# A change to a kernel

A Trainium2 kernel in Tile. Each change is traced through the code before it is run; then its result is given, and at the end why.

## The inputs

The reference program's inputs, by name, type and shape:

~~~text
x: float32 [2708, 128]
adj: float32 [2708, 2708]
L0_gnn_W: float32 [128, 128]
L1_gnn_msg_w: float32 [128, 256]
L1_gnn_msg_b: float32 [128]
L1_gnn_upd_w: float32 [128, 256]
L1_gnn_upd_b: float32 [128]
L1_gnn_ln_w: float32 [128]
L1_gnn_ln_b: float32 [128]
~~~

## The kernel

This version passes the check below.

~~~python
from contextlib import ExitStack
import numpy as np
import concourse.bass as bass
import concourse.tile as tile
from concourse import mybir
from concourse.masks import make_identity
from concourse._compat import with_exitstack
F32 = mybir.dt.float32
U32 = mybir.dt.uint32
BF16 = mybir.dt.bfloat16
I32 = mybir.dt.int32
AF = mybir.ActivationFunctionType
OP = mybir.AluOpType
AX = mybir.AxisListType
P = 128
BALL_EPS = 1e-5
MIN_NORM = 1e-15
DEN_EPS = 1e-10
LN_EPS = 1e-5
MAGIC = 1597463007.0
FAR = 6.103033
BREAKS = (11, 18)
CHUNKS = [(0, 10), (10, 17), (17, 22)]
GROUPS = [(0, 8), (8, 6), (14, 4), (18, 2), (20, 2)]
EARLY = 8
FETCH = 14
SPLIT, BITS = 10, 16
RING = 7
def group_of(b):
    if b == 0:
        return [
            [(0, 1, 8), (1, 2, 8)],
            [(2, 4, 8), (4, 6, 4), (6, 8, 4)],
            [(8, 10, 4), (10, 12, 4), (12, 14, 4), (14, 16, 4)],
            [(16, 19, 4), (19, 22, 4)],
        ]
    s = [4, 2, 2, 1] if b == 1 else [2, 1, 1, 1] if b < 9 else [1] * 4
    return [[(0, 4, s[0]), (4, 10, s[1]), (10, 16, s[2]), (16, 22, s[3])]]
TILES = [6, 6, 5, 3, 8, 7, 5, 5, 4, 4, 4, 4, 4, 3, 3, 4, 3, 3, 3, 3, 3, 3, 3, 2, 1]
LATE = [0, 0, 4, 3, 3, 3, 2, 2, 2, 2, 2, 2, 2, 1, 2, 2, 2, 2, 2, 2, 2, 2, 2, 1, 1]
SPAN = 8192.0
def lists():
    out, t, c = [], 0, 0
    for b in range(22):
        for groups in group_of(b):
            n, late = TILES[len(out)], LATE[len(out)]
            wa = 8 * sum(g[2] for g in groups if g[0] < SPLIT)
            wb = 8 * sum(g[2] for g in groups if g[0] >= SPLIT)
            wa, wb = wa + 8 * (wa > 0), wb + 8 * (wb > 0)
            out.append((b, groups, c, wa, wb, t, n, late))
            t += n
            c += wa + wb
    return out, t, c
@with_exitstack
def hyperbolic_then_message_kernel(
    ctx: ExitStack,
    tc: tile.TileContext,
    adj: bass.AP,
    adj_t: bass.AP,
    x_nm: bass.AP,
    x_t: bass.AP,
    pack: bass.AP,
    table: bass.AP,
    out: bass.AP,
):
    nc = tc.nc
    N, D = adj.shape[0], P
    assert N % 2 == 0
    NB = (N + P - 1) // P
    NP = NB * P
    rows = [min(P, N - b * P) for b in range(NB)]
    full = NB if rows[-1] == P else NB - 1
    LISTS, NT, NC = lists()
    CMAX = max(v[3] + v[4] for v in LISTS)
    NL = len(LISTS)
    TMAX = max(TILES)
    const = ctx.enter_context(tc.tile_pool(name="const", bufs=1))
    big = ctx.enter_context(tc.tile_pool(name="big", bufs=1))
    sc = ctx.enter_context(tc.tile_pool(name="sc", bufs=1))
    ps = ctx.enter_context(tc.tile_pool(name="ps", bufs=2, space=bass.MemoryType.PSUM))
    pk = const.tile([P, pack.shape[1]], F32, name="pk")
    nc.scalar.dma_start(pk, pack)
    w0_sb, wT, rowvec, o = pk[:, :D], pk[:, D : 5 * D].rearrange("p (i d) -> p i d", d=D), {}, 5 * D
    for name in ("ub", "lw", "lb", "mbr"):
        rowvec[name] = pk[:, o : o + D]
        o += D
    mb, dg = pk[:, o : o + 1], pk[:, o + 1 : o + 1 + NB]
    xT = big.tile([P, NP], F32, name="xT")
    x_sb = big.tile([P, NB, D], F32, name="x_sb")
    for q, (to, of) in enumerate(((xT, x_t), (x_sb.rearrange("p b d -> p (b d)"), x_nm))):
        for h in range(2):
            s = slice(h * NP // 2, (h + 1) * NP // 2)
            nc.sync.dma_start(to[:, s], of[:, s])
    ident = const.tile([P, P], F32, name="ident")
    make_identity(nc, ident)
    ones = const.tile([P, P], F32, name="ones")
    nc.gpsimd.memset(ones, 1.0)
    nhalf = const.tile([P, 1], F32, name="nhalf")
    nc.gpsimd.memset(nhalf, -0.5)
    ones_b = const.tile([P, P], BF16, name="ones_b")
    nc.gpsimd.memset(ones_b, 1.0)
    tri = const.tile([P, P], BF16, name="tri")
    nc.gpsimd.affine_select(
        tri, ones_b, pattern=[[1, P]], compare_op=OP.is_gt, fill=0.0, base=0, channel_multiplier=-1
    )
    loose = dict(allow_small_or_imprecise_dtypes=True)
    iota = const.tile([P, TMAX * P], F32, name="iota")
    nc.gpsimd.iota(iota, pattern=[[1, TMAX * P]], base=0, channel_multiplier=0, **loose)
    iotaN = const.tile([P, P], F32, name="iotaN")
    nc.gpsimd.tensor_scalar(iotaN, iota[:, :P], float(N), 1.0, op0=OP.mult, op1=OP.add)
    nc.gpsimd.tensor_scalar_add(iota, iota, 0.5)
    place = const.tile([P, TMAX], F32, name="place")
    nc.gpsimd.iota(place, pattern=[[P, TMAX]], base=1, channel_multiplier=1, **loose)
    nc.gpsimd.tensor_scalar(place, place, SPAN, float(BITS * P), op0=OP.mult, op1=OP.add)
    zs = []
    for i in range(2):
        z = const.tile([P, CMAX + 1], F32, name=f"z{i}")
        nc.gpsimd.iota(z[:, 0:1], pattern=[[0, 1]], base=0, channel_multiplier=1, **loose)
        nc.gpsimd.tensor_scalar(z[:, 0:1], z[:, 0:1], float(N), 1.0, op0=OP.mult, op1=OP.add)
        zs.append(z)
    key = const.tile([P, BITS], I32, name="key")
    nc.gpsimd.iota(key, pattern=[[-1, BITS]], base=127 + 23, channel_multiplier=0)
    nc.vector.tensor_scalar(key, key, 23, None, op0=OP.logical_shift_left)
    kd = const.tile([P, BITS, P], BF16, name="kd")
    nc.gpsimd.affine_select(
        kd,
        key.bitcast(F32).unsqueeze(2).to_broadcast([P, BITS, P]),
        pattern=[[0, BITS], [-1, P]],
        compare_op=OP.is_equal,
        fill=0.0,
        base=0,
        channel_multiplier=1,
    )
    mrow = const.tile([1, 4, P], BF16, name="mrow")
    nc.gpsimd.iota(mrow, pattern=[[0, 4], [-1, P]], base=P, channel_multiplier=0, **loose)
    R = big.tile([P, NT, P], F32, name="R")
    J = const.tile([P, NT], U32, name="J")
    V = const.tile([P, NT], F32, name="V")
    rid = const.tile([P, NT], F32, name="rid")
    top = const.tile([P, NC], F32, name="top")
    limit = const.tile([P, NT], F32, name="limit")
    nc.gpsimd.memset(limit, N - 1.0)
    for _, _, _, wa, wb, t0, n, late in LISTS:
        if n > late:
            nc.gpsimd.memset(limit[:, t0 : t0 + n - late], SPLIT * P - 1.0)
    deg = const.tile([P, NL, 3], F32, name="deg")
    nc.gpsimd.memset(deg, 0.0)
    oe = const.tile([P, NL, 2], F32, name="oe")
    signs = const.tile([P, NB], F32, name="signs")
    poss = const.tile([P, NL], F32, name="poss")
    cap = const.tile([P, NL], F32, name="cap")
    least = const.tile([P, NL], F32, name="least")
    for l, (_, _, _, wa, wb, _, n, late) in enumerate(LISTS):
        nc.gpsimd.memset(cap[:, l : l + 1], float(n * P))
        nc.gpsimd.memset(least[:, l : l + 1], float((n - late) * P if wa and wb else 0))
    of_block = {b: [l for l, v in enumerate(LISTS) if v[0] == b] for b in range(NB)}
    def gather(o, src, at):
        nc.gpsimd.indirect_dma_start(
            out=o, out_offset=None, in_=src, in_offset=bass.IndirectOffsetOnAxis(ap=at, axis=0)
        )
    mx = big.tile([P, NB, D], F32, name="mx")
    y = big.tile([P, NB, D + 2], F32, name="y")
    nom = big.tile([P, NB, D + 2], F32, name="nom")
    def bank(name, bufs=2):
        return ps.tile([P, 512], F32, name=name, bufs=bufs)
    def flat(t):
        return t.rearrange("p b d -> p (b d)")
    def wide(t, n):
        return t.unsqueeze(1).to_broadcast([P, n, D])
    count = [0]
    def cols(n):
        count[0] += 1
        return sc.tile([P, NB], F32, name=f"c{count[0]}")[:, :n]
    def rsqrt(v, n, pool=None):
        if pool is None:
            h, t, o = cols(n).bitcast(I32), cols(n), cols(n)
        else:
            h = pool.tile([P, n], I32, name="rh")
            t = pool.tile([P, n], F32, name="rt")
            o = pool.tile([P, n], F32, name="ro")
        nc.vector.tensor_scalar(h, v.bitcast(I32), 1, None, op0=OP.arith_shift_right)
        nc.vector.tensor_scalar(o.bitcast(I32), h, -1.0, MAGIC, op0=OP.mult, op1=OP.add)
        for _ in range(3):
            nc.vector.tensor_mul(t, o, o)
            nc.vector.scalar_tensor_tensor(t, t, -0.5, v, op0=OP.mult, op1=OP.mult)
            nc.vector.scalar_tensor_tensor(o, t, 1.5, o, op0=OP.add, op1=OP.mult)
        return o
    def root(ss, n):
        a, o = cols(n), cols(n)
        nc.vector.tensor_scalar_max(a, ss, MIN_NORM * MIN_NORM)
        q = rsqrt(a, n)
        nc.vector.tensor_mul(o, a, q)
        return o, q
    def artanh(v, n):
        z, zz, p, a, b = (cols(n) for _ in range(5))
        nc.vector.tensor_scalar_min(z, v, 1.0 - BALL_EPS)
        nc.vector.tensor_scalar(a, z, -1.0, 1.0, op0=OP.mult, op1=OP.add)
        nc.vector.reciprocal(a, a)
        nc.vector.scalar_tensor_tensor(b, z, 1.0, a, op0=OP.add, op1=OP.mult)
        nc.scalar.activation(b, b, AF.Ln)
        nc.vector.tensor_mul(zz, z, z)
        nc.vector.tensor_scalar_mul(p, zz, 1.0 / 15)
        for k in (13, 11, 9, 7, 5, 3):
            nc.vector.scalar_tensor_tensor(p, p, 1.0 / k, zz, op0=OP.add, op1=OP.mult)
        nc.vector.scalar_tensor_tensor(p, p, 1.0, z, op0=OP.add, op1=OP.mult)
        nc.vector.scalar_tensor_tensor(p, z, 0.25, p, op0=OP.is_lt, op1=OP.mult)
        nc.vector.scalar_tensor_tensor(a, z, 0.25, b, op0=OP.is_ge, op1=OP.mult)
        nc.vector.scalar_tensor_tensor(p, a, 0.5, p, op0=OP.mult, op1=OP.add)
        return p
    def touch(func, after):
        nc.scalar.activation(cols(1), after[:, 0:1], func)
    stream = ctx.enter_context(tc.tile_pool(name="stream", bufs=2))
    small = ctx.enter_context(tc.tile_pool(name="small", bufs=2))
    edge = ctx.enter_context(tc.tile_pool(name="edge", bufs=2))
    fin = ctx.enter_context(tc.tile_pool(name="fin", bufs=2))
    ss_x, ss_m = cols(NB), cols(NB)
    touch(AF.Ln, ones)
    quads = [(g, min(4, NB - g)) for g in range(0, NB, 4)]
    for g, n in quads:
        mp = bank("kx")
        for k in range(n):
            s = slice((g + k) * P, (g + k + 1) * P)
            nc.tensor.matmul(mp[:, k * P : (k + 1) * P], lhsT=xT[:, s], rhs=w0_sb, start=True, stop=True)
        setup = nc.scalar.copy(flat(mx[:, g : g + n, :]), mp[:, : n * P])
        t = small.tile([P, 4, D], F32, name="work", bufs=3)
        nc.vector.tensor_mul(t[:, :n, :], mx[:, g : g + n, :], mx[:, g : g + n, :])
        nc.vector.tensor_reduce(ss_m[:, g : g + n], t[:, :n, :], axis=AX.X, op=OP.add)
    for b in range(NB):
        t = small.tile([P, D], F32, name="junk")
        setup = nc.scalar.activation(t, x_sb[:, b, :], AF.Square, accum_out=ss_x[:, b : b + 1])
    xn, xq = root(ss_x, NB)
    ax = artanh(xn, NB)
    nc.vector.tensor_mul(ax, ax, xq)
    touch(AF.Tanh, ax)
    mxn, mxq = root(ss_m, NB)
    a, th, u, v, c = (cols(NB) for _ in range(5))
    nc.vector.tensor_mul(a, ax, mxn)
    nc.scalar.activation(u, a, AF.Exp, scale=-2.0)
    nc.scalar.activation(th, a, AF.Tanh)
    nc.vector.tensor_scalar_add(v, u, 1.0)
    nc.vector.reciprocal(v, v)
    nc.vector.tensor_mul(v, v, v)
    nc.vector.scalar_tensor_tensor(v, u, 4.0, v, op0=OP.mult, op1=OP.mult)
    nc.vector.tensor_scalar_max(v, v, BALL_EPS)
    nc.vector.reciprocal(v, v)
    nc.vector.tensor_mul(c, th, mxq)
    nc.vector.scalar_tensor_tensor(c, v, 2.0, c, op0=OP.mult, op1=OP.mult)
    nc.vector.memset(y[:, :, D + 1 : D + 2], 1.0)
    nc.vector.tensor_scalar(y[:, :, D], v, 2.0, -1.0, op0=OP.mult, op1=OP.add)
    for g, n in quads:
        nc.vector.tensor_mul(
            y[:, g : g + n, :D], mx[:, g : g + n, :], c[:, g : g + n].unsqueeze(2).to_broadcast([P, n, D])
        )
    ss, ssp = (sc.tile([P, NB], F32, name=name) for name in ("ss", "ssp"))
    products = []
    def layer0(b):
        aT = stream.tile([P, NB, P], F32, name="aT")
        nc.sync.dma_start(aT, adj_t[b])
        sgn = stream.tile([P, NB, P], BF16, name="sgn", bufs=1)
        nc.scalar.activation(sgn, aT, AF.Sign, accum_out=signs[:, b : b + 1])
        op = bank("mp", 3)
        for j in range(NB):
            if j in BREAKS:
                yield
            p = nc.tensor.matmul(
                op[:, : D + 2], lhsT=aT[:, j, :], rhs=y[:, j, :], start=(j == 0), stop=(j == NB - 1)
            )
        products.append(p)
        nc.vector.scalar_tensor_tensor(
            nom[:, b, :], y[:, b, :], dg[:, b : b + 1], op[:, : D + 2], op0=OP.mult, op1=OP.add
        )
        v, t = nom[:, b, :D], small.tile([P, D], F32, name="junk")
        nc.scalar.activation(t, v, AF.Square, accum_out=ss[:, b : b + 1])
        t = small.tile([P, D], F32, name="junk_p", bufs=1)
        nc.vector.scalar_tensor_tensor(
            t, v, 0.0, v, op0=OP.max, op1=OP.mult, accum_out=ssp[:, b : b + 1]
        )
        yield sgn
    def keys(l, sgn):
        b, groups, c0, wa, wb, *_ = LISTS[l]
        w = len(groups) * P
        kp = bank("kx")
        nc.tensor.matmul(
            kp[:, :w], lhsT=ones_b[0:1, :], rhs=mrow.rearrange("p g m -> p (g m)")[:, :w], start=True, stop=False
        )
        for i, (j0, j1, _) in enumerate(groups):
            for j in range(j0, j1):
                q = j if j0 < SPLIT else j - NB + BITS
                nc.tensor.matmul(
                    kp[:, i * P : (i + 1) * P], lhsT=sgn[:, j, :], rhs=kd[:, q, :], start=False,
                    stop=(i == len(groups) - 1 and j == j1 - 1),
                )
        c = c0 + 8 * (wa > 0)
        for i, (_, _, S) in enumerate(groups):
            seg = kp[:, i * P : (i + 1) * P].rearrange("p (m s) -> p s m", s=S)
            for s in range(S):
                nc.vector.max(top[:, c : c + 8], seg[:, s, :])
                c += 8
        t = small.tile([P, 4 * P], BF16, name="junk_s", bufs=1)
        nc.scalar.activation(t[:, :w], kp[:, :w], AF.Sign, accum_out=poss[:, l : l + 1])
    EXP = 0x7F800000
    def extract(l):
        b, groups, c0, wa, wb, t0, n, late = LISTS[l]
        C = wa + wb
        def tmp(name, dt=F32, w=CMAX):
            return small.tile([P, w], dt, name=name, bufs=2 if name in ("m", "whole") else 1)[:, :C]
        tk = top[:, c0 : c0 + C]
        u0, u1 = 8 * (wa > 0), C - 8 * (wb > 0)
        lead, rest = tmp("lead"), tmp("rest")
        nc.vector.tensor_scalar(
            lead.bitcast(I32)[:, u0:u1], tk.bitcast(I32)[:, u0:u1], EXP, None, op0=OP.bitwise_and
        )
        nc.vector.tensor_tensor(rest[:, u0:u1], tk[:, u0:u1], lead[:, u0:u1], op=OP.subtract)
        if wa:
            nc.vector.max(tk[:, 0:8], rest[:, 8:wa])
        if wb:
            nc.vector.max(tk[:, C - 8 : C], rest[:, wa : C - 8])
        m = tmp("m")
        parts = [(k, s) for k, s in ((0, slice(0, wa)), (1, slice(wa, C))) if s.stop > s.start]
        for k, s in parts:
            nc.vector.tensor_scalar(
                m[:, s], tk[:, s], 256.0, None, op0=OP.is_ge, op1=OP.add, accum_out=deg[:, l, k + 1 : k + 2]
            )
        whole = tmp("whole", I32)
        nc.scalar.copy(whole, tk)
        op = bank("sel", 1)
        db = small.tile([P, 3], BF16, name="db")
        nc.scalar.copy(db, deg[:, l, :])
        nc.tensor.matmul(op[:, 0:2], lhsT=tri, rhs=db[:, 1:3], start=True, stop=False)
        nc.tensor.matmul(op[:, 0:2], lhsT=ones_b, rhs=db[:, 0:2], start=False, stop=True)
        nc.scalar.copy(oe[:, l, :], op[:, 0:2])
        mid = small.tile([P, 2], F32, name="mid")
        nc.vector.scalar_tensor_tensor(mid, op[:, 0:2], -2.0, deg[:, l, 1:3], op0=OP.mult, op1=OP.subtract)
        for k, _ in parts:
            first = n - late if k and wa else 0
            dl = deg[:, l, k + 1 : k + 2]
            for k0 in range(first, n, 4):
                k1 = min(n, k0 + 4)
                r0 = small.tile([P, 4 * P], F32, name="work", bufs=3)[:, : (k1 - k0) * P]
                nc.scalar.activation(r0, iota[:, k0 * P : k1 * P], AF.Abs, scale=2.0, bias=mid[:, k : k + 1])
                o = flat(R[:, t0 + k0 : t0 + k1, :])
                if k and wa:
                    nc.vector.scalar_tensor_tensor(o, r0, dl, o, op0=OP.is_lt, op1=OP.add)
                else:
                    nc.vector.tensor_scalar(o, r0, dl, None, op0=OP.is_lt)
        yield
        scan, code = tmp("scan"), tmp("code")
        bits, low = tmp("bits", I32), tmp("low", I32)
        nc.vector.tensor_scalar(
            bits, tk.bitcast(I32), 16, 0x7F80, op0=OP.logical_shift_right, op1=OP.bitwise_and
        )
        nc.vector.tensor_scalar(low, whole, 255, None, op0=OP.bitwise_and)
        for k, s in parts:
            nc.vector.tensor_tensor_scan(scan[:, s], m[:, s], m[:, s], oe[:, l, k : k + 1], op0=OP.add, op1=OP.max)
            nc.vector.scalar_tensor_tensor(
                code[:, s], bits[:, s], 17281.0 + P * (NB - BITS) * k, low[:, s], op0=OP.subtract, op1=OP.add
            )
        z = zs[l % 2][:, : C + 1]
        nc.vector.scalar_tensor_tensor(z[:, 1:], scan, SPAN, code, op0=OP.mult, op1=OP.add)
        F = small.tile([P, TMAX], U32, name="F", bufs=3)
        step = 512 // (C + 1)
        for k0 in range(0, n, step):
            k1 = min(n, k0 + step)
            w = k1 - k0
            t = slice(t0 + k0, t0 + k1)
            sp = bank("sel", 1)[:, : w * (C + 1)].rearrange("p (t c) -> p t c", t=w)
            for k in range(w):
                nc.tensor.matmul(sp[:, k, :], lhsT=R[:, t0 + k0 + k, :], rhs=z, start=True, stop=True)
            dist = small.tile([P, 512], F32, name="work", bufs=3)[:, : w * C].rearrange("p (t c) -> p t c", t=w)
            nc.vector.tensor_tensor(
                dist, sp[:, :, 1:], place[:, k0:k1].unsqueeze(2).to_broadcast([P, w, C]), op=OP.subtract
            )
            nc.scalar.copy(rid[:, t], sp[:, :, 0])
            near = small.tile([P, TMAX], F32, name="near")[:, :w]
            nc.vector.tensor_reduce(near, dist, axis=AX.X, op=OP.min, apply_absolute_value=True)
            nc.vector.scalar_tensor_tensor(J[:, t], near, -1.0, limit[:, t], op0=OP.add, op1=OP.min)
            nc.vector.scalar_tensor_tensor(
                F[:, k0:k1], J[:, t], float(b * P * N - 1), rid[:, t], op0=OP.add, op1=OP.add
            )
        for t in range(t0, t0 + n):
            gather(V[:, t : t + 1], adj.rearrange("i (j o) -> (i j) o", o=1), F[:, t - t0 : t - t0 + 1])
    x1, x1T, gd = x_sb, xT, nom
    s_nm = mx
    def layer0_end(b0, b1):
        n = b1 - b0
        sb = slice(b0, b1)
        count[0] = 0
        touch(AF.Ln, ones)
        den, r = nom[:, sb, D], nom[:, sb, D + 1]
        di, t, v, e, f = (cols(n) for _ in range(5))
        nc.vector.tensor_scalar_max(di, den, DEN_EPS)
        nc.vector.tensor_scalar_min(t, den, -DEN_EPS)
        nc.vector.scalar_tensor_tensor(di, den, 0.0, di, op0=OP.is_ge, op1=OP.mult)
        nc.vector.scalar_tensor_tensor(t, den, 0.0, t, op0=OP.is_lt, op1=OP.mult)
        nc.vector.tensor_add(di, di, t)
        nc.vector.reciprocal(di, di)
        nc.vector.tensor_mul(v, di, di)
        nc.vector.tensor_mul(v, v, ss[:, sb])
        tn, tq = root(v, n)
        a = artanh(tn, n)
        touch(AF.Gelu, a)
        nc.vector.scalar_tensor_tensor(e, a, 0.5, r, op0=OP.mult, op1=OP.mult)
        nc.vector.tensor_scalar(e, e, FAR, -FAR, op0=OP.min, op1=OP.max)
        nc.vector.tensor_mul(e, e, tq)
        nc.vector.tensor_mul(e, e, di)
        w, p = cols(n), cols(n)
        nc.vector.tensor_sub(w, ss[:, sb], ssp[:, sb])
        nc.vector.scalar_tensor_tensor(p, e, 0.0, ssp[:, sb], op0=OP.is_ge, op1=OP.mult)
        nc.vector.tensor_scalar(t, e, 0.0, None, op0=OP.is_lt)
        nc.vector.scalar_tensor_tensor(w, w, 0.0, t, op0=OP.max, op1=OP.mult)
        nc.vector.tensor_add(w, w, p)
        nc.vector.tensor_mul(t, e, e)
        nc.vector.tensor_mul(w, w, t)
        un, uq = root(w, n)
        nc.scalar.activation(f, un, AF.Tanh)
        nc.vector.tensor_mul(f, f, uq)
        nc.vector.tensor_mul(f, f, e)
        yield
        st, mv = sc.tile([P, n, 6], F32, name=f"st{b0}"), sc.tile([P, n, 2], F32, name=f"mv{b0}")
        parts = [(g, min(4, b1 - g)) for g in range(b0, b1, 4)]
        for g, gn in parts:
            tm = nom[:, g : g + gn, :D]
            for k in range(gn):
                nc.scalar.activation(nom[:, g + k, :D], nom[:, g + k, :D], AF.Relu, scale=f[:, g + k - b0 : g + k - b0 + 1])
            nc.vector.tensor_add(tm, tm, x_sb[:, g : g + gn, :])
            for k in range(gn):
                nc.vector.bn_stats(st[:, g + k - b0, :], nom[:, g + k, :D])
                nc.vector.bn_aggr(mv[:, g + k - b0, :], st[:, g + k - b0, :])
        ve = cols(n)
        nc.vector.tensor_scalar_add(ve, mv[:, :, 1], LN_EPS)
        rs = rsqrt(ve, n)
        yield
        for g, gn in parts:
            tp = bank("kx")
            for k in range(gn):
                i = g + k - b0
                nc.vector.tensor_scalar(
                    x1[:, g + k, :], nom[:, g + k, :D], mv[:, i, 0:1], rs[:, i : i + 1], op0=OP.subtract, op1=OP.mult
                )
                nc.tensor.transpose(tp[:, k * P : (k + 1) * P], x1[:, g + k, :], ident)
            nc.scalar.copy(x1T[:, g * P : (g + gn) * P], tp[:, : gn * P])
            dt = edge.tile([P, 4, D], F32, name="dt", bufs=1)
            for k0 in range(0, gn, 2):
                n2 = min(2, gn - k0)
                sd = bank("X")
                for k in range(n2):
                    i = slice((g + k0 + k) * P, (g + k0 + k + 1) * P)
                    nc.tensor.matmul(
                        sd[:, 2 * k * D : 2 * (k + 1) * D], lhsT=x1T[:, i], rhs=flat(wT[:, 0:2, :]), start=True, stop=True
                    )
                sd = sd.rearrange("p (b h d) -> p h b d", h=2, d=D)[:, :, :n2, :]
                nc.scalar.copy(dt[:, k0 : k0 + n2, :], sd[:, 1])
                i = slice(g + k0, g + k0 + n2)
                nc.vector.tensor_add(s_nm[:, i, :], sd[:, 0], wide(rowvec["mbr"], n2))
            nc.sync.dma_start(
                table[g * P : (g + gn) * P, :].rearrange("(b p) d -> p b d", p=P), dt[:, :gn, :]
            )
            nc.vector.tensor_add(gd[:, g : g + gn, :D], s_nm[:, g : g + gn, :], dt[:, :gn, :])
            nc.scalar.activation(gd[:, g : g + gn, :D], gd[:, g : g + gn, :D], AF.Gelu)
            for k in range(g, g + gn):
                nc.scalar.mul(gd[:, k, :D], gd[:, k, :D], dg[:, k : k + 1])
            yield
    xlb = y
    def moments(v, st, mv, ks, k0=0):
        for k in ks:
            nc.vector.bn_stats(st[:, k - k0, :], v[:, k, :])
            nc.vector.bn_aggr(mv[:, k, :], st[:, k - k0, :])
    def inverse_root(ve, n, pool, last):
        if not last:
            return rsqrt(ve, n, pool)
        o = pool.tile([P, n], F32, name="ro")
        nc.gpsimd.tensor_tensor(o, ve, nhalf[:, 0:1].to_broadcast([P, n]), op=OP.pow)
        return o
    def update(h, k, b, ags):
        up = bank("sel", 1)
        s = slice(b * P, (b + 1) * P)
        nc.tensor.matmul(up[:, :D], lhsT=x1T[:, s], rhs=wT[:, 2, :], start=True, stop=False)
        for ag in ags:
            nc.tensor.matmul(up[:, :D], lhsT=ag, rhs=wT[:, 3, :], start=False, stop=False)
        nc.tensor.matmul(up[:, :D], lhsT=ones[0:1, :], rhs=rowvec["ub"][0:1, :], start=False, stop=True)
        nc.scalar.activation(h[:, k, :], up[:, :D], AF.Gelu)
    def finish(h, b0, n, pool, last):
        mv = mvs.pop(b0)
        ve = pool.tile([P, n], F32, name="ve1")
        nc.vector.tensor_scalar_add(ve, mv[:, :, 1], LN_EPS)
        rs = inverse_root(ve, n, pool, last)
        yield
        st = pool.tile([P, n, 6], F32, name="st1")
        mw = pool.tile([P, n, 2], F32, name="mv1")
        for k in range(n):
            v = h[:, k, :]
            nc.vector.scalar_tensor_tensor(v, v, mv[:, k, 0:1], rowvec["lw"], op0=OP.subtract, op1=OP.mult)
            nc.vector.scalar_tensor_tensor(v, v, rs[:, k : k + 1], xlb[:, b0 + k, :D], op0=OP.mult, op1=OP.add)
            moments(h, st, mw, [k])
            if k % 2 and k + 1 < n:
                yield
        ve = pool.tile([P, n], F32, name="ve1")
        nc.vector.tensor_scalar_add(ve, mw[:, :, 1], LN_EPS)
        yield
        rs = inverse_root(ve, n, pool, last)
        if not last:
            nb = pool.tile([P, n], F32, name="nb")
            nc.vector.scalar_tensor_tensor(nb, mw[:, :, 0], -1.0, rs, op0=OP.mult, op1=OP.mult)
        for k in range(n):
            v, r = h[:, k, :], rows[b0 + k]
            if last:
                nc.vector.tensor_scalar(v, v, mw[:, k, 0:1], rs[:, k : k + 1], op0=OP.subtract, op1=OP.mult)
            else:
                nc.scalar.activation(v, v, AF.Identity, scale=rs[:, k : k + 1], bias=nb[:, k : k + 1])
            nc.sync.dma_start(out[(b0 + k) * P : (b0 + k) * P + r, :], h[:r, k, :])
        yield
    mvs = {}
    def first(h, b0, n, pool, k):
        if k == 0:
            mvs[b0] = pool.tile([P, n, 2], F32, name="mv0")
        st = pool.tile([P, 1, 6], F32, name="st0")
        nc.vector.tensor_add(h[:, k, :], h[:, k, :], x1[:, b0 + k, :])
        moments(h, st, mvs[b0], [k], k)
    def node(h, k, b, b0, n, more, pool=fin):
        agT = edge.tile([P, P], F32, name="agT")
        nc.scalar.copy(agT, sums.pop(b)[:, :P])
        yield
        update(h, k, b, [agT, *more])
        yield
        first(h, b0, n, pool, k)
        if k == n - 1:
            yield
            yield from finish(h, b0, n, pool, last=(b == NB - 1))
    queue = []
    def step():
        for g in list(queue):
            if next(g, queue) is queue:
                queue.remove(g)
    def own(b, ag):
        nc.tensor.matmul(ag[:, :P], lhsT=gd[:, b, :D], rhs=ident, start=True, stop=False)
    early, late, soon = {}, {}, set()
    for b in range(NB):
        spans = [(t0, t0 + n - lt, t0 + n) for l in of_block[b] for *_, t0, n, lt in [LISTS[l]]]
        early[b] = [t for a, e, _ in spans for t in range(a, e)]
        late[b] = [t for _, e, z in spans for t in range(e, z)]
        soon.update(early[b])
    def fours(parts, before):
        v = [(b, t, t == ts[0], t == ts[-1], before) for b, ts in parts for t in ts]
        return [v[k : k + 4] for k in range(0, len(v), 4)]
    work = fours([(b, early[b]) for b in range(EARLY)], True)
    ahead = len(work)
    work += fours([(b, late[b] if b < EARLY else early[b] + late[b]) for b in range(NB)], False)
    rooms, sums, whole = [], {}, []
    done = [0]
    group = {b: (g0, gn) for g0, gn in GROUPS for b in range(g0, g0 + gn)}
    def fetch():
        if len(rooms) < (len(work) if whole else ahead):
            dd = edge.tile([P, 4, P], F32, name="dd", bufs=RING)
            for k, (_, t, *_) in enumerate(work[len(rooms)]):
                gather(dd[:, k, :], table[: SPLIT * P] if t in soon else table, J[:, t : t + 1])
            rooms.append(dd)
    def messages():
        q, ts = done[0], work[done[0]]
        done[0] += 1
        w = len(ts)
        dd = rooms[q][:, :w, :]
        X = bank("kx" if q >= ahead and q % 2 else "X").rearrange("p (t d) -> p t d", d=D)[:, :w, :]
        rv = edge.tile([P, 4, P], F32, name="rv", bufs=3)
        for k, (b, t, *_) in enumerate(ts):
            nc.tensor.matmul(X[:, k, :], lhsT=R[:, t, :], rhs=s_nm[:, b, :], start=True, stop=True)
            nc.vector.tensor_scalar(
                rv[:, k, :], iotaN, rid[:, t : t + 1], V[:, t : t + 1], op0=OP.is_equal, op1=OP.mult
            )
        nc.vector.tensor_tensor(dd, X, dd, op=OP.add)
        nc.scalar.activation(dd, dd, AF.Gelu)
        for k, (b, t, first, final, before) in enumerate(ts):
            mine = before or b >= EARLY
            if first:
                while len(sums) > 2:
                    step()
                sums[b] = bank("mp", 3)
                if mine:
                    own(b, sums[b])
            nc.tensor.matmul(
                sums[b][:, :P], lhsT=dd[:, k, :], rhs=rv[:, k, :], start=(first and not mine), stop=final
            )
            if final and before:
                nc.scalar.copy(gd[:, b, :D], sums.pop(b)[:, :P])
            elif final:
                g0, gn = group[b]
                queue.append(node(gd[:, g0 : g0 + gn, :D], b - g0, b, g0, gn, [gd[:, b, :D]] if b < EARLY else []))
        fetch()
        step()
    ends, found, placed = [], [], []
    with tc.issue_after(setup.ins):
        for b in range(NB):
            block = layer0(b)
            next(block)
            for x in placed:
                next(x, None)
            placed = []
            next(block)
            for x in found:
                next(x)
            placed, found = found, []
            sgn = next(block)
            for l in of_block[b]:
                keys(l, sgn)
                found.append(extract(l))
            if b == 0 or b == NB - 1:
                for x in found:
                    next(x)
                    next(x, None)
                for x in placed:
                    next(x, None)
                found, placed = [], []
            for e in ends:
                next(e, None)
                next(e, None)
            if b >= FETCH:
                fetch()
            for b0, b1 in CHUNKS:
                if b == b1 - 1 and b1 < NB:
                    ends.append(layer0_end(b0, b1))
                    next(ends[-1])
    for e in ends:
        for _ in e:
            pass
    for _ in layer0_end(*CHUNKS[-1]):
        with tc.issue_after(products[-1].ins):
            for _ in range(2):
                messages()
    whole.append(True)
    while len(rooms) < done[0] + RING:
        fetch()
    for g, n in quads:
        nc.vector.tensor_add(xlb[:, g : g + n, :D], x1[:, g : g + n, :], wide(rowvec["lb"], n))
    while done[0] < len(work):
        messages()
    while queue:
        step()
    bad = sc.tile([P, NL], F32, name="bad")
    nc.vector.tensor_add(bad, oe[:, :, 1], deg[:, :, 2])
    nc.vector.tensor_tensor(bad, bad, cap, op=OP.is_gt)
    low_ = sc.tile([P, NL], F32, name="low_")
    nc.vector.tensor_tensor(low_, oe[:, :, 1], least, op=OP.is_lt)
    nc.vector.tensor_add(bad, bad, low_)
    runs = []
    for _, _, c0, wa, wb, *_ in LISTS:
        if runs and runs[-1][2:4] == (wa, wb):
            runs[-1] = (*runs[-1][:4], runs[-1][4] + 1)
        else:
            runs.append((c0, 0, wa, wb, 1))
    seconds = [
        top[:, c0 : c0 + k * (wa + wb)].rearrange("p (k w) -> p k w", w=wa + wb)[:, :, s]
        for c0, _, wa, wb, k in runs
        for s in ([slice(0, 8)] if wa else []) + ([slice(wa + wb - 8, wa + wb)] if wb else [])
    ]
    bad1 = sc.tile([P, len(seconds) + 2], F32, name="bad1")
    for i, v in enumerate(seconds):
        k = v.shape[1]
        f = small.tile([P, NL, 8], F32, name="bits3")[:, :k, :]
        nc.vector.tensor_scalar(f.bitcast(I32), v.bitcast(I32), EXP, None, op0=OP.bitwise_and)
        nc.vector.tensor_tensor(f, v, f, op=OP.subtract)
        nc.vector.tensor_reduce(bad1[:, i : i + 1], f, axis=AX.XY, op=OP.max)
    nc.vector.tensor_reduce(
        bad1[:, -2:-1], top.rearrange("p (k e) -> p k e", e=8)[:, :, 7], axis=AX.X, op=OP.max
    )
    nc.vector.tensor_scalar(bad1[:, :-1], bad1[:, :-1], 256.0, None, op0=OP.is_ge)
    nc.vector.tensor_reduce(bad1[:, -1:], bad, axis=AX.X, op=OP.max)
    flags = sc.tile([P, 2], F32, name="flags")
    nc.vector.tensor_reduce(flags[:, 0:1], bad1, axis=AX.X, op=OP.max)
    nc.vector.tensor_reduce(flags[:, 1:2], poss, axis=AX.X, op=OP.add)
    nc.vector.tensor_scalar(
        flags[:, 1:2], flags[:, 1:2], float(P * sum(len(v[1]) for v in LISTS)), None, op0=OP.not_equal
    )
    cnt = sc.tile([P, 2], F32, name="cnt")
    nc.vector.tensor_reduce(cnt[:, 0:1], signs, axis=AX.X, op=OP.add)
    nc.vector.tensor_reduce(cnt[:, 1:2], deg.rearrange("p l k -> p (l k)"), axis=AX.X, op=OP.add)
    bp = bank("sel", 1)
    nc.tensor.matmul(bp[:, 0:2], lhsT=ones, rhs=flags, start=True, stop=True)
    nc.tensor.matmul(bp[:, 2:4], lhsT=ones, rhs=cnt, start=True, stop=True)
    tot = sc.tile([P, 4], F32, name="tot")
    nc.scalar.copy(tot, bp[:, 0:4])
    nc.vector.tensor_tensor(tot[:, 2:3], tot[:, 2:3], tot[:, 3:4], op=OP.not_equal)
    nc.vector.tensor_add(tot[:, 0:1], tot[:, 0:1], tot[:, 1:2])
    nc.vector.tensor_add(tot[:, 0:1], tot[:, 0:1], tot[:, 2:3])
    flag = sc.tile([P, 1], I32, name="flag")
    nc.vector.tensor_copy(flag, tot[:, 0:1])
    dense = nc.values_load(flag[0:1, 0:1], min_val=0, max_val=2 * P + 1)
    with tc.If(dense > 0):
        with tc.tile_pool(name="dn", bufs=1) as dn:
            room = R.rearrange("p t i -> p (t i)")
            dT, sT, agT, row = (room[:, k * NP : (k + 1) * NP] for k in range(4))
            ge = flat(mx)
            nc.vector.memset(agT, 0.0)
            for c0 in range(0, NP, 512):
                c1_ = min(NP, c0 + 512)
                dp = bank("mp", 3)
                nc.tensor.matmul(dp[:, : c1_ - c0], lhsT=wT[:, 1, :], rhs=x1T[:, c0:c1_], start=True, stop=True)
                nc.vector.tensor_copy(dT[:, c0:c1_], dp[:, : c1_ - c0])
                sp = bank("kx")
                nc.tensor.matmul(sp[:, : c1_ - c0], lhsT=wT[:, 0, :], rhs=x1T[:, c0:c1_], start=True, stop=True)
                nc.vector.tensor_scalar_add(sT[:, c0:c1_], sp[:, : c1_ - c0], mb)
            with tc.For_i(0, N, 1) as i:
                nc.sync.dma_start(row[:, :N], adj[bass.ds(i, 1), :].to_broadcast([P, N]))
                nc.scalar.activation(ge[:, :N], dT[:, :N], AF.Gelu, bias=sT[:, bass.ds(i, 1)])
                nc.vector.tensor_mul(ge[:, :N], ge[:, :N], row[:, :N])
                nc.vector.tensor_reduce(agT[:, bass.ds(i, 1)], ge[:, :N], axis=AX.X, op=OP.add)
            for b in range(NB):
                h = dn.tile([P, 1, D], F32, name="h")
                update(h, 0, b, [agT[:, b * P : (b + 1) * P]])
                first(h, b, 1, dn, 0)
                for _ in finish(h, b, 1, dn, last=False):
                    pass
_INS = [
    "x",
    "adj",
    "L0_gnn_W",
    "L1_gnn_msg_w",
    "L1_gnn_msg_b",
    "L1_gnn_upd_w",
    "L1_gnn_upd_b",
    "L1_gnn_ln_w",
    "L1_gnn_ln_b",
]
def by_partition(a, w):
    n = a.shape[0]
    nb = (n + P - 1) // P
    whole = np.zeros((nb * P, w), a.dtype)
    whole[:n] = a.reshape(n, w)
    return whole.reshape(nb, P, w).transpose(1, 0, 2).reshape(P, nb * w)
def layouts(x, adj, w0, msg_w, msg_b, upd_w, upd_b, ln_w, ln_b):
    n = adj.shape[0]
    nb = (n + P - 1) // P
    whole = np.zeros((nb * P, nb * P), adj.dtype)
    whole[:n, :n] = adj
    np.fill_diagonal(whole, 0.0)
    t = whole.reshape(nb, P, nb, P).transpose(0, 3, 2, 1)
    xt = np.zeros((P, nb * P), x.dtype)
    xt[:, :n] = x.T
    parts = [w0] + [w[:, h * P : (h + 1) * P].T for w in (msg_w, upd_w) for h in (0, 1)]
    parts += [np.broadcast_to(v, (P, P)) for v in (upd_b, ln_w, ln_b, msg_b)]
    parts += [msg_b.reshape(P, 1), by_partition(np.diagonal(adj), 1)]
    return {
        "adj_t": np.ascontiguousarray(t),
        "x_nm": by_partition(x, P),
        "x_t": xt,
        "pack": np.ascontiguousarray(np.concatenate(parts, axis=1)),
    }
def kernel(**inputs):
    import numpy as _np
    import concourse.bacc as _bacc
    import concourse.tile as _tile
    from concourse import mybir as _mybir
    from concourse.bass_utils import run_bass_kernel_spmd as _run
    nc = _bacc.Bacc("TRN2", target_bir_lowering=False, num_devices=1)
    arrays = {}
    def put(name, a):
        a = _np.ascontiguousarray(a)
        arrays[f"in_{name}_dram"] = a
        return nc.dram_tensor(f"in_{name}_dram", a.shape, _mybir.dt.from_np(a.dtype), kind="ExternalInput").ap()
    arrays_in = [_np.asarray(inputs[name]) for name in _INS]
    adj = put("adj", arrays_in[1])
    args = {name: put(name, a) for name, a in layouts(*arrays_in).items()}
    shape = arrays_in[0].shape
    table = nc.dram_tensor("table_dram", (-(-shape[0] // P) * P, P), F32, kind="Internal").ap()
    out = nc.dram_tensor("out_0_dram", shape, _mybir.dt.from_np(_np.dtype("float32")), kind="ExternalOutput").ap()
    with _tile.TileContext(nc) as tc:
        hyperbolic_then_message_kernel(
            tc,
            adj,
            *args.values(),
            table,
            out,
        )
    r = _run(nc, [arrays], core_ids=[0])
    return r.results[0]["out_0_dram"]
~~~

## The check

Each version is built for the chip and then run in the instruction-level simulator with its race detector on. The run must end, and the outputs must be finite and agree with the reference within bounds. A version can fail by a data race, a semaphore race, a deadlock, NaN or inf, wrong values, a read of memory that it has not written, or a refusal by the build. The simulator fills memory that was never written with NaN and refuses most reads of bytes that still belong to an earlier tile. Tile gives a tile its slot at its first write; tiles of one tag take their slots in the order in which the code first writes them, while other ready work may be reordered; a deadlock over slots is found when the kernel is built.

## Change 1, to the kernel above

~~~diff
--- before.py
+++ after.py
@@ -20,24 +20,25 @@
 MAGIC = 1597463007.0
 FAR = 6.103033
 BREAKS = (11, 18)
-CHUNKS = [(0, 10), (10, 17), (17, 22)]
+CHUNKS = [(0, 13), (13, 18), (18, 22)]
 GROUPS = [(0, 8), (8, 6), (14, 4), (18, 2), (20, 2)]
 EARLY = 8
 FETCH = 14
-SPLIT, BITS = 10, 16
+SPLIT, BITS = 13, 16
 RING = 7
 def group_of(b):
     if b == 0:
         return [
             [(0, 1, 8), (1, 2, 8)],
             [(2, 4, 8), (4, 6, 4), (6, 8, 4)],
-            [(8, 10, 4), (10, 12, 4), (12, 14, 4), (14, 16, 4)],
+            [(8, 10, 4), (10, 13, 4), (13, 14, 4), (14, 16, 4)],
             [(16, 19, 4), (19, 22, 4)],
         ]
-    s = [4, 2, 2, 1] if b == 1 else [2, 1, 1, 1] if b < 9 else [1] * 4
-    return [[(0, 4, s[0]), (4, 10, s[1]), (10, 16, s[2]), (16, 22, s[3])]]
+    if b == 1:
+        return [[(0, 4, 4), (4, 8, 2), (8, 13, 2), (13, 22, 2)]]
+    return [[(0, 4, 2 if b < 9 else 1), (4, 13, 1), (13, 22, 1)]]
 TILES = [6, 6, 5, 3, 8, 7, 5, 5, 4, 4, 4, 4, 4, 3, 3, 4, 3, 3, 3, 3, 3, 3, 3, 2, 1]
-LATE = [0, 0, 4, 3, 3, 3, 2, 2, 2, 2, 2, 2, 2, 1, 2, 2, 2, 2, 2, 2, 2, 2, 2, 1, 1]
+LATE = [0, 0, 2, 3, 3, 3, 2, 2, 2, 2, 2, 2, 2, 1, 1, 2, 1, 1, 2, 2, 2, 2, 2, 1, 1]
 SPAN = 8192.0
 def lists():
     out, t, c = [], 0, 0
@@ -171,8 +172,11 @@
     def cols(n):
         count[0] += 1
         return sc.tile([P, NB], F32, name=f"c{count[0]}")[:, :n]
-    def rsqrt(v, n, pool=None):
-        if pool is None:
+    def rsqrt(v, n, pool=None, two=False):
+        if two:
+            h, t, o = (sc.tile([P, 2, NB], F32, name=f"two{k}")[:, :, :n] for k in range(3))
+            h = h.bitcast(I32)
+        elif pool is None:
             h, t, o = cols(n).bitcast(I32), cols(n), cols(n)
         else:
             h = pool.tile([P, n], I32, name="rh")
@@ -212,7 +216,7 @@
     stream = ctx.enter_context(tc.tile_pool(name="stream", bufs=2))
     small = ctx.enter_context(tc.tile_pool(name="small", bufs=2))
     edge = ctx.enter_context(tc.tile_pool(name="edge", bufs=2))
-    fin = ctx.enter_context(tc.tile_pool(name="fin", bufs=2))
+    fin = ctx.enter_context(tc.tile_pool(name="fin", bufs=4))
     ss_x, ss_m = cols(NB), cols(NB)
     touch(AF.Ln, ones)
     quads = [(g, min(4, NB - g)) for g in range(0, NB, 4)]
@@ -251,7 +255,8 @@
         nc.vector.tensor_mul(
             y[:, g : g + n, :D], mx[:, g : g + n, :], c[:, g : g + n].unsqueeze(2).to_broadcast([P, n, D])
         )
-    ss, ssp = (sc.tile([P, NB], F32, name=name) for name in ("ss", "ssp"))
+    both = sc.tile([P, 2, NB], F32, name="both")
+    ss, sp = both[:, 0], both[:, 1]
     products = []
     def layer0(b):
         aT = stream.tile([P, NB, P], F32, name="aT")
@@ -273,7 +278,7 @@
         nc.scalar.activation(t, v, AF.Square, accum_out=ss[:, b : b + 1])
         t = small.tile([P, D], F32, name="junk_p", bufs=1)
         nc.vector.scalar_tensor_tensor(
-            t, v, 0.0, v, op0=OP.max, op1=OP.mult, accum_out=ssp[:, b : b + 1]
+            t, v, 0.0, v, op0=OP.max, op1=OP.mult, accum_out=sp[:, b : b + 1]
         )
         yield sgn
     def keys(l, sgn):
@@ -387,34 +392,30 @@
         count[0] = 0
         touch(AF.Ln, ones)
         den, r = nom[:, sb, D], nom[:, sb, D + 1]
-        di, t, v, e, f = (cols(n) for _ in range(5))
-        nc.vector.tensor_scalar_max(di, den, DEN_EPS)
-        nc.vector.tensor_scalar_min(t, den, -DEN_EPS)
-        nc.vector.scalar_tensor_tensor(di, den, 0.0, di, op0=OP.is_ge, op1=OP.mult)
-        nc.vector.scalar_tensor_tensor(t, den, 0.0, t, op0=OP.is_lt, op1=OP.mult)
-        nc.vector.tensor_add(di, di, t)
+        di, sr, w, p, neg, e, f = (cols(n) for _ in range(7))
+        nc.vector.scalar_tensor_tensor(di, den, -1.0, den, op0=OP.mult, op1=OP.max)
+        nc.vector.tensor_scalar_max(di, di, DEN_EPS)
         nc.vector.reciprocal(di, di)
-        nc.vector.tensor_mul(v, di, di)
-        nc.vector.tensor_mul(v, v, ss[:, sb])
-        tn, tq = root(v, n)
-        a = artanh(tn, n)
-        touch(AF.Gelu, a)
-        nc.vector.scalar_tensor_tensor(e, a, 0.5, r, op0=OP.mult, op1=OP.mult)
+        nc.vector.tensor_scalar(sr, den, 0.0, 0.5, op0=OP.is_ge, op1=OP.subtract)
+        nc.vector.tensor_mul(sr, sr, r)
+        nc.vector.tensor_sub(w, ss[:, sb], sp[:, sb])
+        nc.vector.scalar_tensor_tensor(p, sr, 0.0, sp[:, sb], op0=OP.is_ge, op1=OP.mult)
+        nc.vector.tensor_scalar(neg, sr, 0.0, None, op0=OP.is_lt)
+        nc.vector.scalar_tensor_tensor(w, w, 0.0, neg, op0=OP.max, op1=OP.mult)
+        nc.vector.tensor_add(sp[:, sb], w, p)
+        a = sc.tile([P, 2, NB], F32, name="norms")[:, :, :n]
+        nc.vector.tensor_scalar_max(a, both[:, :, sb], MIN_NORM * MIN_NORM)
+        q = rsqrt(a, n, two=True)
+        nc.vector.tensor_mul(a, a, q)
+        nc.vector.tensor_mul(f, a[:, 0], di)
+        t = artanh(f, n)
+        touch(AF.Gelu, t)
+        nc.vector.tensor_mul(e, t, sr)
         nc.vector.tensor_scalar(e, e, FAR, -FAR, op0=OP.min, op1=OP.max)
-        nc.vector.tensor_mul(e, e, tq)
-        nc.vector.tensor_mul(e, e, di)
-        w, p = cols(n), cols(n)
-        nc.vector.tensor_sub(w, ss[:, sb], ssp[:, sb])
-        nc.vector.scalar_tensor_tensor(p, e, 0.0, ssp[:, sb], op0=OP.is_ge, op1=OP.mult)
-        nc.vector.tensor_scalar(t, e, 0.0, None, op0=OP.is_lt)
-        nc.vector.scalar_tensor_tensor(w, w, 0.0, t, op0=OP.max, op1=OP.mult)
-        nc.vector.tensor_add(w, w, p)
-        nc.vector.tensor_mul(t, e, e)
-        nc.vector.tensor_mul(w, w, t)
-        un, uq = root(w, n)
-        nc.scalar.activation(f, un, AF.Tanh)
-        nc.vector.tensor_mul(f, f, uq)
-        nc.vector.tensor_mul(f, f, e)
+        nc.vector.tensor_mul(e, e, q[:, 0])
+        nc.vector.tensor_mul(w, e, a[:, 1])
+        nc.scalar.activation(f, w, AF.Tanh)
+        nc.vector.tensor_mul(f, f, q[:, 1])
         yield
         st, mv = sc.tile([P, n, 6], F32, name=f"st{b0}"), sc.tile([P, n, 2], F32, name=f"mv{b0}")
         parts = [(g, min(4, b1 - g)) for g in range(b0, b1, 4)]
@@ -610,8 +611,8 @@
                     next(x, None)
                 found, placed = [], []
             for e in ends:
-                next(e, None)
-                next(e, None)
+                for _ in range(3):
+                    next(e, None)
             if b >= FETCH:
                 fetch()
             for b0, b1 in CHUNKS:
~~~

### Trace

1. The diff, hunk by hunk.
 - Constants: `CHUNKS` becomes (0,13),(13,18),(18,22), and `SPLIT` goes 10→13. The groups and `LATE` change, so the widths `wa`/`wb`, `NC`, `top`, `limit`, `least` and `first` move.
 - `rsqrt` gains `two`, with tags `two0..2` in `sc`, bufs 1, shape [P,2,NB].
 - `fin` bufs go 2→4.
 - `ss`, `ssp` become views `ss`, `sp` of one tile `both`. `layer0` accumulates into `sp`.
 - `layer0_end` stage 1 is rewritten, with a new tag `norms`.
 - Pending chunk generators advance three steps per block instead of two.

2. Key encoding. `q = j if j0 < SPLIT else j - NB + BITS`. Part A has j 0..12, so q 0..12. Part B has j 13..21, so q 7..15. Both stay within `kd`'s 16 entries. Weights are 2^(23-q), from 2^23 down to 2^8, and a group sum plus `mrow` (at most 128) stays under 2^24, exact in fp32. No group crosses 13: (10,13) and (13,14) in list 2, (8,13) and (13,22) at b=1, (4,13) and (13,22) later.

3. Decode. `bits` = 128(150-q) and `low` = 128-m, so `code` = 2047 - 128q - 768k - m. For k=1, 128q + 768 = 128j. Hence `code` = 2047 - column in both parts, whatever `SPLIT` is. `place` minus that gives column+1, and `J` subtracts 1.

4. Widths.
 - List 0: 136+0. List 1: 136+0. List 2: 72+72. List 3: 0+72. b=1: 72+24. b=2..8: 32+16. b=9..21: 24+16.
 - `NC` = 136+136+144+72+96+336+520 = 1440. `CMAX` stays 144, so `step` for list 2 is 512//145 = 3, or 435 fp32 in one bank.
 - There are 25 lists against 25 entries in `TILES` and `LATE`. Lists 0 and 1 have `late` 0 and no part B; list 3 has `late` = n = 3.
 - For a three-group list `keys` uses w=384, and the stop flag falls at i=2, j=21. That closes.

5. Does the wider fold lose edges? Nine blocks now share 128 positions. A third edge at one position leaves a remainder of at least 256 in `seconds`. An eighth occupied entry shows in column 7 of `top`. Too few part-A edges shows in `least`, too many in `cap`. Each raises `dense`, which recomputes every output row. So a poor guess costs time, not values. Whether the input raises the flag depends on data not printed.

6. Gathers against table writes. Early tiles read `table[: SPLIT * P]`, rows 0..1663, and `limit` clamps at 1663. `fetch` starts at b=14. Chunk 0 has parts (0,4),(4,4),(8,4),(12,1).
 - b=12: generator created and run to its first yield.
 - b=13: three steps, covering the variance stage and parts 0 and 4.
 - b=14: parts 8 and 12, then end.
 
 The `ends` loop stands before `if b >= FETCH: fetch()`, so all 13 blocks of the table are written in code order before the first gather. Two steps per block would have reached only part 0 at b=13 and parts 4 and 8 at b=14, leaving block 12 late; the third step closes this. Chunk 1 starts at b=17 and takes its variance stage and parts 13 and 17 at b=18. Its rows start at 1664, outside the early gathers.

7. Ring of `dd`. Early tiles for b<8: 6+6+3+0+5+4+3+3+2+2+2 = 36, so `ahead` = 9. Fetches at b=14..21 make 8 rooms in 7 slots. Room 7 waits for message 0. Does message 0 need anything behind that gather? It reads room 0, `R`, `rid`, `V` and `s_nm` of block 0, all produced earlier; nothing on the Pool queue behind room 7 feeds it. No cycle.
 The last chunk (18,22) has one part, so three yields give 6 messages, all below `ahead`. Room 8 is fetched inside message 0. Then rooms grow to 6+7 = 13; room 12 reuses the slot of room 5, already consumed. Messages 6, 7, 8 still precede every late tile, so `gd[:, b]` holds its early sum before `node` overwrites it.
 `late[b]` for b=0 has 2+3 tiles and every later block has at least one, so each node is queued.

8. PSUM. `kx` 2, `mp` 3, `X` 2, `sel` 1 still total 8 banks. No chunk step holds a bank across a yield, so the third step per block adds no bank lifetime.

9. `both`. Column b of `ss` comes from the Square `accum_out`, column b of `sp` from the vector `accum_out`, both before `yield sgn`. At b=12 columns 0..12 are written, so `both[:, :, sb]` reads nothing unwritten. `sp[:, sb]` is replaced by w+p first, which is intended. The name `sp` is local in `extract`; the `sp = bank("kx")` in the dense branch rebinds only after all `layer0_end` calls.

10. Tags. `count[0] = 0` restarts c1 per chunk. Stage 1 takes 1+7+5+1 = 14 names, then `ve` and three, making 18, below the 24 of setup. `f` (c8) lives across yields, but chunk 0 ends at b=14 before chunk 1 at b=17, and `finish` passes a pool and takes no `cols`. `two*` and `norms` die within stage 1.

11. Arithmetic.
 - `di` = 1/max(|den|, eps) and `sr` = ±0.5·r. `norms` holds sqrt(ss) and sqrt(w), w here standing for the sum w+p, and q their inverses. `artanh` gets sqrt(ss)/|den|, as before.
 - `e` = artanh·sr is clamped symmetrically, then divided by sqrt(ss); the old tq·di has the same magnitude, with the sign of den now in `sr`.
 - The sign test on `sr` matches that on old `e`·sign, because artanh is nonnegative.
 - `f` = tanh(e·sqrt w)/sqrt w equals tanh(|e|·sqrt w)·e/(|e|·sqrt w).
 - Padded rows: den=r=ss=0. Then di = 1e10, a = 1e-15, f = 1e-5, e = 0, f = 0, all finite. With w=0 on a real row, q is 1e15 and tanh's argument about e·1e-15, so f is finite and the ReLU result is zero.

12. Operands. The [P,2,n] patterns are SBUF fp32, or int32 views of equal size, step 1 inside. All inputs start at partition 0, so the different-quadrant hang of the Trainium skill's Vector engine page does not arise.

13. Space, bytes per partition, padded to 32.
 - `big` 107392; `const` 25760; `stream` 28160; `small` 16352; `edge` 23552; `sc` about 4480; `fin` 4×512 = 2048; `dn` about 800.
 - Sum about 208544. The Trainium skill's SBUF page leaves 224-16, about 208 KiB, so about 4.3 KB remains. `fin` adds 1024 and the paired tiles about 770, while `top` gives back 608.

14. `fin` with 4 slots only loosens slot waits.

15. Weighing. No step found a fault. The riskiest new access is the early gather of rows up to 1663 at b=14, closed by the three-step loop `for _ in range(3): next(e, None)` standing before `fetch()`. What remains is the flag on unseen data, with a dense path that still gives correct rows, and the space margin. The forecast is a pass.

Verdict before the run: it passes the check (chance of passing: 85 in 100).

### Result

The version passed the check.

## Why change 1 passed

A near version deadlocked:

~~~text
DeadlockException: Deadlock detected!
Tile ve1_5131 (needed by I-5132, InstTensorScalarPtr from kernel.py::487) is waiting for a slot of tag 've1' (without tag= or offset=, a tile's tag is its name) of pool 'fin' (bufs=2); all of that tag's slots are held by ve1_5117, ve1_5129.
If the tiles on a line above must be live at the same time, raise bufs= for their tag or give some of them another tag.
  line 766, in kernel: with _tile.TileContext(nc) as tc:
~~~

From that version to this one:

~~~diff
--- before.py
+++ after.py
@@ -217,5 +217,5 @@
     small = ctx.enter_context(tc.tile_pool(name="small", bufs=2))
     edge = ctx.enter_context(tc.tile_pool(name="edge", bufs=2))
-    fin = ctx.enter_context(tc.tile_pool(name="fin", bufs=2))
+    fin = ctx.enter_context(tc.tile_pool(name="fin", bufs=4))
     ss_x, ss_m = cols(NB), cols(NB)
     touch(AF.Ln, ones)
@@ -393,6 +393,7 @@
         touch(AF.Ln, ones)
         den, r = nom[:, sb, D], nom[:, sb, D + 1]
-        di, sr, w, p, neg, sg, e, f = (cols(n) for _ in range(8))
-        nc.vector.tensor_scalar(di, den, DEN_EPS, None, op0=OP.abs_max)
+        di, sr, w, p, neg, e, f = (cols(n) for _ in range(7))
+        nc.vector.scalar_tensor_tensor(di, den, -1.0, den, op0=OP.mult, op1=OP.max)
+        nc.vector.tensor_scalar_max(di, di, DEN_EPS)
         nc.vector.reciprocal(di, di)
         nc.vector.tensor_scalar(sr, den, 0.0, 0.5, op0=OP.is_ge, op1=OP.subtract)
@@ -403,10 +404,8 @@
         nc.vector.scalar_tensor_tensor(w, w, 0.0, neg, op0=OP.max, op1=OP.mult)
         nc.vector.tensor_add(sp[:, sb], w, p)
-        nc.vector.tensor_scalar(sg, neg, -2.0, 1.0, op0=OP.mult, op1=OP.add)
         a = sc.tile([P, 2, NB], F32, name="norms")[:, :, :n]
         nc.vector.tensor_scalar_max(a, both[:, :, sb], MIN_NORM * MIN_NORM)
         q = rsqrt(a, n, two=True)
         nc.vector.tensor_mul(a, a, q)
-        nc.vector.tensor_mul(sg, sg, q[:, 1])
         nc.vector.tensor_mul(f, a[:, 0], di)
         t = artanh(f, n)
@@ -415,7 +414,7 @@
         nc.vector.tensor_scalar(e, e, FAR, -FAR, op0=OP.min, op1=OP.max)
         nc.vector.tensor_mul(e, e, q[:, 0])
-        nc.vector.scalar_tensor_tensor(w, e, 0.0, a[:, 1], op0=OP.abs_max, op1=OP.mult)
+        nc.vector.tensor_mul(w, e, a[:, 1])
         nc.scalar.activation(f, w, AF.Tanh)
-        nc.vector.tensor_mul(f, f, sg)
+        nc.vector.tensor_mul(f, f, q[:, 1])
         yield
         st, mv = sc.tile([P, n, 6], F32, name=f"st{b0}"), sc.tile([P, n, 2], F32, name=f"mv{b0}")
@@ -613,6 +612,6 @@
                 found, placed = [], []
             for e in ends:
-                next(e, None)
-                next(e, None)
+                for _ in range(3):
+                    next(e, None)
             if b >= FETCH:
                 fetch()
~~~

It could most easily have broken in `finish`. Its second `ve` is written, then a `yield`, and only then read by `inverse_root`. `LATE[2]` 4→2 drops two late tiles of block 0, shifting the fours. Counting late messages from 1, blocks 17, 19 and 21 end in messages 14, 15 and 16 (in the passing kernel 14, 16 and 17). Numbering the `step()` calls alike, step 19 writes the second `ve` of group (14,4), the second of (18,2) and the first of (20,2).

Three live tiles meet two slots. The message agrees: `ve1_5117` and `ve1_5129` hold, `ve1_5131` waits. The likely cycle is that the holders' readers write `ro` after the waiter's `ro` in code order, and that one needs the waiter. The rule comes from the stated slot order and the message. `fin` with `bufs=4` breaks it; likely this line alone, as the arithmetic edits and third chunk step do not touch the tag (not run separately).

In the passing kernel, step 19 writes only the second of (14,4) and first of (18,2). Step 20 reads the former before the next two writes, so two slots sufficed.

On a chip. No chip run of this version is shown, and a pass in the simulator leaves that open.

The trace in hindsight. The forecast was right, but the deciding risk was missed. Step 14 gave `fin` one line, "only loosens slot waits". That is true, yet it never asked whether `LATE` now makes three `ve1` tiles live. Step 7 tested the `dd` ring but not the queued `finish` generators. Step 15 ranked the early gather as riskiest. One detail of step 4 is too broad: list 1 also has three groups, and there the stop flag falls at i=2, j=7, not j=21, which does no harm. The recounts hold: `NC` 1440, early tiles 36, `ahead` 9, names 18 against 24, space 208544 bytes of about 208 KiB. The pass settles step 13's space doubt and the slot waits; it does not show which path `dense` took in step 5.

To carry over. When tile counts shift which message ends each group, list by `step()`, in code order, the live tiles of each tag in the queued generators, those held across a `yield` and those written and read within the step, and compare the peak with `bufs`.
